# A change to a kernel

A Trainium2 kernel in raw Bass. Each change is traced through the code before it is run; then its result is given, and at the end why.

## The inputs

The reference program's inputs, by name, type and shape:

~~~text
x: float32 [4, 256, 256]
itok_BxS_13_99985: int32 [4, 256]
ctx_2048: float32 [4, 256, 256]
L0_attn_kv_k: float32 [32, 128, 256]
L0_attn_kv_v: float32 [32, 128, 256]
L0_attn_Wq: float32 [256, 256]
L0_attn_Wo: float32 [256, 256]
L0_ffn_gate_w: float32 [64, 256]
L0_ffn_w_gate_up: float32 [64, 352, 256]
L0_ffn_w_down: float32 [64, 256, 176]
L0_ffn_ws_gate_up: float32 [704, 256]
L0_ffn_ws_down: float32 [256, 352]
~~~

## The kernel

This version passes the check below. Parts that the changes do not touch are left out, as marked.

~~~python
import numpy as np
import concourse.bass as bass
from concourse import mybir
from contextlib import ExitStack
F32 = mybir.dt.float32
BF16 = mybir.dt.bfloat16
I32 = mybir.dt.int32
U32 = mybir.dt.uint32
ALU = mybir.AluOpType
ACT = mybir.ActivationFunctionType
AX = mybir.AxisListType
P = 128
T, D = 1024, 256
DC = D // P
QT = T // P
HEADS, HD = 16, 16
KV = 4096
KT = KV // P
# ... lines 19 to 22 left out
ROWS = len(GROUPS) * HD
# ... lines 24 to 26 left out
HALF = 512
PAIRS = QT * KV // 1024
FIRST_PAIRS = 4
STEPS = 2 * KT
# ... lines 31 to 41 stand in the diff
    flat = oT[:, :, :].rearrange("p h t -> p (h t)")
    taken = [0]
    def early(*shape):
        size = int(np.prod(shape))
# ... lines 46 to 66 left out
    vstage = [sb(f"vstage{b}", [P, KT, HD], F32) for b in range(2)]
    vpad = [sb(f"vpad{b}", [P, KT, 32], F32) for b in range(2)]
    weights = sb("weights", [P, 2, 4, T], F32)
    keep = dict(keep, ids=weights[:, 0, 0, :].bitcast(I32), idf=weights[:, 0, 1, :], ge=weights[:, 1, 0:3, :])
    mx4 = sb("mx4", [P, QT, 4], F32)
    mneg = sb("mneg", [P, QT], F32)
    mres = sb("mres", [P, QT], F32)
# ... lines 74 to 80 stand in the diff
    Qb = Mb[:, :, :].rearrange("p a (b n) -> p (a b) n", b=2)
    kparts = nc.dram_tensor("kparts", [3, D, KV], BF16, kind="Internal").ap()
    qparts = nc.dram_tensor("qparts", [3, D, T], BF16, kind="Internal").ap()
    s_x = sem("s_x")
    s_ksrc = [[sem(f"s_ksrc{c}{i}") for i in range(len(ksrc[c]))] for c in range(DC)]
# ... lines 86 to 89 left out
    s_ks = sem("s_ks")
    s_kp = sem("s_kp")
    s_kpo = sem("s_kpo")
# ... lines 93 to 99 stand in the diff
    s_v = sem("s_v")
    s_mx = sem("s_mx")
    s_mred = sem("s_mred")
# ... lines 103 to 106 left out
    s_st = sem("s_st")
# ... lines 108 to 116 left out
    def _(sp):
# ... lines 118 to 130 left out
        def load_stack(h, b):
            row = 0
            for part, n in RUNS:
                rows = slice(row, row + n * HD)
# ... lines 135 to 137 left out
                sp.dma_start(qstack[b][rows, :],
                             qparts[0:n, bass.ds(h * HD, HD), :]).then_inc(s_stack[b], 16)
                row += n * HD
        def load_v(h, b):
            sp.dma_start(vstage[b][:, :, :], a["v"][bass.ds(h, 1), :, :].rearrange("o p n -> p (o n)")
                         .rearrange("p (k d) -> p k d", k=KT)).then_inc(s_vload[b], 16)
# ... lines 144 to 147 left out
        sp.dma_start(keep["ids"][:, :], a["ids"].rearrange("(o t) -> o t", o=1).broadcast_to([P, T])).then_inc(s_ids, 16)
# ... lines 149 to 170 left out
        def head(h, b, stack, v):
# ... lines 172 to 174 left out
            if stack:
                sp.wait_ge(s_st, h * STEPS)
                sp.wait_ge(s_qm, h)
                load_stack(h + AHEAD, (b + AHEAD) % RING)
# ... lines 179 to 188 stand in the diff
            for b in range(RING):
# ... lines 190 to 196 stand in the diff
        order = [0]
        def link(ins):
            order[0] += 1
            ins.then_inc(s_kpo, 1)
            pool.wait_ge(s_kpo, order[0])
        def select(m, compare, base=0, pattern=None, fill=1.0):
            link(nc.gpsimd.affine_select(out=m, in_=m, compare_op=compare, fill=fill, base=base,
                                         pattern=pattern or [[-1, m.shape[1]]], channel_multiplier=1))
# ... lines 205 to 219 left out
        pool.wait_ge(s_zero, 1)
        def pad_v(h, b, nth, waits):
# ... lines 222 to 225 left out
            nc.gpsimd.tensor_tensor(vpad[b][:, :, 0:HD], vstage[b][:, :, :],
                                    zero[:, :].rearrange("p (k d) -> p k d", k=KT), ALU.add).then_inc(s_v, 1)
# ... lines 228 to 239 left out
        pool.sem_inc(s_const, 1)
        for i in range(NCHS[1]):
# ... lines 242 to 244 left out
            src, res, part = ksrc[1][i % 2], kres[1][i % 2], kpart[1][i % 2]
# ... lines 246 to 257 left out
    def _(act):
        for n in range(4):
            act.wait_ge(s_q, n + 1)
            nc.scalar.activation(qpart[:, n, 0, :], Qb[:, n, :], ACT.Copy).then_inc(s_qc, 1)
            act.wait_ge(s_qs, 2 * n + 1)
            nc.scalar.activation(qpart[:, n, 1, :], qres[:, (n % 2) * HALF:(n % 2 + 1) * HALF],
                                 ACT.Copy).then_inc(s_qc, 1)
        for i in range(NCHS[0]):
# ... lines 266 to 268 left out
            nc.scalar.activation(kpart[0][i % 2][:, 0, :], ksrc[0][i][:, :], ACT.Copy).then_inc(s_kc, 1)
            act.wait_ge(s_ks, 2 * i + 1)
            nc.scalar.activation(kpart[0][i % 2][:, 1, :], kres[0][i % 2][:, :], ACT.Copy).then_inc(s_kc, 1)
        def move_rows(h, b):
            act.wait_ge(s_mt, h + 1)
            nc.scalar.activation(qstack[b][ROWS:ROWS + MROWS, :], Sb[ROWS:ROWS + MROWS, :, :]
                                 .rearrange("p a n -> p (a n)"), ACT.Copy).then_inc(s_qm, 1)
        def head(h, b, last):
            for n in range(STEPS):
                kt, half = n // 2, n % 2
                s = kt // 4
                act.wait_ge(s_st, STEPS * h + n + 1)
# ... lines 281 to 286 left out
            for half in range(2):
                act.wait_ge(s_pv, FREE + 4 * SG * (h + 1) - 2 + 2 * half)
                nc.scalar.activation(oT[:, bass.ds(h, 1), half * HALF:(half + 1) * HALF].rearrange("p o n -> p (o n)"),
                                     Ob[:, half, :], ACT.Copy).then_inc(s_ot, 1)
# ... lines 291 to 297 left out
    def _(dve):
        nc.vector.memset(zero[:, :], 0.0).then_inc(s_zero, 1)
# ... lines 300 to 307 left out
        for i in range(NCHS[0]):
            src, res, part = ksrc[0][i], kres[0][i % 2], kpart[0][i % 2]
            dve.wait_ge(s_kc, 2 * i + 1)
            nc.vector.tensor_tensor(res[:, :], src[:, :], part[:, 0, :], ALU.subtract).then_inc(s_ks, 1)
# ... lines 312 to 316 left out
        def link(ins, count):
            ins.then_inc(s_mch, 1)
            dve.wait_ge(s_mch, count)
# ... lines 320 to 342 left out
    def _(pe):
# ... lines 344 to 376 left out
        def head(h, b, nth, left):
            nb = (b + 1) % RING
            pe.wait_ge(s_qm, h + 1)
            for kt in range(KT):
                for half in range(2):
# ... lines 382 to 384 left out
                    nc.tensor.matmul(Sb[:, half, :], kstack[b][:, kt * P:(kt + 1) * P],
                                     qstack[b][:, half * HALF:(half + 1) * HALF], start=True, stop=True
                                     ).then_inc(s_st, 1)
# ... lines 388 to 411 left out
        pe.sem_inc(s_pv, FREE)
        pe.sem_inc(s_ot, 2)
# ... lines 414 to 418 left out
def project_and_experts(nc, ctx, oT, keep):
    sb = lambda name, shape, dt: ctx.enter_context(nc.sbuf_tensor(name, shape, dt))
    sem = lambda name: ctx.enter_context(nc.semaphore(name))
    banks = [ctx.enter_context(nc.psum_tensor(f"bank{i}", [P, 2, HALF], F32)) for i in range(4)]
    x, woT, ctxT, mask, ident = (keep[n] for n in ("x", "woT", "ctxT", "mask", "ident"))
# ... lines 424 to 435 left out
    hid = oT[:, 0:E1 * 2, :].rearrange("p (e f) t -> p e f t", f=2)
# ... lines 437 to 446 left out
    s_sum = sem("s_sum")
# ... lines 448 to 456 left out
    s_y = sem("s_y")
# ... lines 458 to 466 left out
    def _(sp):
        for g in range(4):
            sp.dma_start(den[:, g, :], oT[32 * g + HD:32 * g + HD + 1, :, :]).then_inc(s_den, 16)
# ... lines 470 to 472 left out
    def _(pool):
        for qt in range(QT):
            pool.wait_ge(s_x1T, qt + 1)
            t = slice(qt * P, (qt + 1) * P)
            for e in (2, 3):
                m = mask[:, e, t].rearrange("p (o t) -> p o t", o=1).broadcast_to([P, DC, P])
                nc.gpsimd.tensor_tensor(xm[:, e, :, t], x1T[:, :, t], m, ALU.mult).then_inc(s_xm[1], 1)
                pool.wait_ge(s_xm[1], 2 * qt + e - 1)
    @block.scalar
    def _(act):
# ... lines 483 to 490 left out
        for qt in range(QT):
            act.wait_ge(s_tr, qt + 1)
            nc.scalar.activation(x1T[:, :, qt * P:(qt + 1) * P], banks[2 + qt % 2][:, 0, 0:D]
                                 .rearrange("p (c n) -> p c n", c=DC), ACT.Copy).then_inc(s_x1T, 1)
        for n in range(4 * E1):
# ... lines 496 to 498 left out
            nc.scalar.activation(silu[:, n % 2, :], banks[n % 4][:, 0, :], ACT.Silu).then_inc(s_si, 1)
        root(2)
    @block.vector
    def _(dve):
        order = [0]
        def link(ins):
            order[0] += 1
            ins.then_inc(s_dch, 1)
            dve.wait_ge(s_dch, order[0])
# ... lines 508 to 511 left out
        for g in range(4):
            dve.wait_ge(s_r, g + 1)
            nc.vector.tensor_tensor(att[:, g, :], banks[g][:, :, :].rearrange("p a n -> p (a n)"), att[:, g, :],
                                    ALU.mult).then_inc(s_att, 1)
        def statistics(nth, qt, bank, base):
            nc.vector.tensor_tensor(base, bank, base, ALU.add).then_inc(s_sum, 1)
            dve.wait_ge(s_sum, nth)
            link(nc.vector.bn_stats(stats[:, qt, :], base))
            link(nc.vector.bn_aggr(mv[:, qt, :], stats[:, qt, :]))
        def deviations(nth):
            nc.vector.tensor_scalar(var[:, :], mv[:, :, 1], EPS, None, ALU.add).then_inc(s_var, 1)
            dve.wait_ge(s_std, nth)
            link(nc.vector.reciprocal(rstd[:, :], std[:, :]))
        def normalise(qt, out, base, done):
            nc.vector.tensor_scalar(out, base, mv[:, qt, 0:1], rstd[:, qt:qt + 1], ALU.subtract,
                                    ALU.mult).then_inc(done, 1)
        for qt in range(QT):
# ... lines 529 to 531 left out
        for qt in range(QT):
            normalise(qt, x1[:, qt, :], x[:, qt, :], s_x1)
        for qt in range(QT):
            dve.wait_ge(s_x1T, qt + 1)
            t = slice(qt * P, (qt + 1) * P)
            for e in (0, 1):
                m = mask[:, e, t].rearrange("p (o t) -> p o t", o=1).broadcast_to([P, DC, P])
                nc.vector.tensor_tensor(xm[:, e, :, t], x1T[:, :, t], m, ALU.mult).then_inc(s_xm[0], 1)
        for n, (e, half, f) in enumerate(order_of_z()):
            dve.wait_ge(s_si, n + 1)
            nc.vector.tensor_tensor(hid[:, e, f, half * HALF:(half + 1) * HALF], banks[n % 4][:, 0, :],
                                    silu[:, n % 2, :], ALU.mult).then_inc(s_h, 1)
        dve.wait_ge(s_x1, QT)
        for qt in range(QT):
            dve.wait_ge(s_y, qt + 1)
            statistics(QT + qt + 1, qt, banks[qt % 2][:, 0, 0:D], x1[:, qt, :])
        deviations(2)
        for qt in range(QT):
            normalise(qt, x[:, qt, :], x1[:, qt, :], s_x2)
    @block.tensor
    def _(pe):
# ... lines 553 to 562 left out
                last = nc.tensor.matmul(banks[g][:, half, :], keep["spread"][:, 4 * g:4 * g + 4, :]
                                        .rearrange("h q m -> h (q m)"), rrow[:, half * HALF:(half + 1) * HALF],
                                        start=True, stop=True)
            last.then_inc(s_r, 1)
        pe.wait_ge(s_att, 4)
        for qt in range(QT):
            if qt >= 2:
                pe.wait_ge(s_sum, qt - 1)
# ... lines 571 to 574 left out
        for qt in range(QT):
# ... lines 576 to 592 left out
        for qt in range(QT):
            if qt >= 2:
                pe.wait_ge(s_sum, QT + qt - 1)
            for e in range(E1):
                for f in range(2):
                    last = nc.tensor.matmul(banks[qt % 2][:, 0, 0:D], hid[:, e, f, qt * P:(qt + 1) * P],
                                            ctxT[:, e, f, :], start=(e == 0 and f == 0), stop=(e == E1 - 1 and f == 1))
            last.then_inc(s_y, 1)
NE, FFN, TOPK = 64, 176, 6
FC = FFN // 2
SF = 2 * FFN
# ... lines 604 to 617 stand in the diff
    scores = sb("scores", [P, QT, NE], F32)
# ... lines 619 to 628 stand in the diff
    ends = sb("ends", [P, NE], F32)
# ... lines 630 to 643 stand in the diff
    xgT = [sb(f"xgT{b}", [P, D], F32) for b in range(2)]
# ... lines 645 to 654 stand in the diff
    var = sb("var3", [P, QT], F32)
    std = sb("std3", [P, QT], F32)
    rstd = sb("rstd3", [P, QT], F32)
    A = [pb(f"A{b}", [P, HALF]) for b in range(2)]
# ... lines 659 to 680 stand in the diff
    s_st = sem("m_st")
# ... lines 682 to 687 stand in the diff
    s_xT = sem("m_xT")
    s_gu = sem("m_gu")
    s_si = sem("m_si")
    s_h = sem("m_h")
    s_th = sem("m_th")
# ... lines 693 to 754 stand in the diff
            act.wait_ge(s_tr, qt + 1)
            nc.scalar.activation(x2T[:, :, qt * P:(qt + 1) * P], A[qt % 2][:, 0:D]
# ... lines 757 to 771 stand in the diff
            nc.scalar.activation(xgT[b][:, :], A[b][:, 0:D], ACT.Copy).then_inc(s_xT, 1)
        def gate(n, b):
# ... lines 774 to 800 stand in the diff
        link(nc.vector.tensor_reduce(red[:, 1, :], scores[:, :, :], AX.X, ALU.add))
# ... lines 802 to 874 stand in the diff
        dve.wait_ge(s_std, 1)
        link(nc.vector.reciprocal(rstd[:, :], std[:, :]))
        for qt in range(QT):
            nc.vector.tensor_scalar(acc[:, qt, :], acc[:, qt, :], mv[:, qt, 0:1], rstd[:, qt:qt + 1], ALU.subtract,
                                    ALU.mult).then_inc(s_y, 1)
    @block.tensor
    def _(pe):
        for qt in range(QT):
# ... lines 883 to 938 stand in the diff
            pe.wait_ge(s_xT, n + 1)
            after(pe, s_h, n - 1, n, 2)
            for c in range(DC):
                last = nc.tensor.matmul(G[b][:, 0:2 * FFN], xgT[b][:, c * P:(c + 1) * P],
                                        wgu[r][:, c * 2 * FFN:(c + 1) * 2 * FFN], start=(c == 0), stop=(c == DC - 1))
            last.then_inc(s_gu, 1)
# ... lines 945 to 970 stand in the diff
            return t[tuple(slice(None) for _ in shape)]
        keep = {
            "x": kept("x", [P, QT, D]),
            "woT": kept("woT", [P, 4, D]),
            "ctxT": kept("ctxT", [P, E1, DC, F1]),
            "mask": kept("mask", [P, E1, T], BF16),
            "ident": kept("ident", [P, P]),
# ... lines 978 to 981 left out
            "swd": kept("swd", [FC, SFC, D]),
            "iota": kept("iota", [P, P]),
            "before": kept("before", [P, P], BF16),
            "upto": kept("upto", [NE, NE]),
            "onesb": kept("onesb", [P, P], BF16),
            "onesf": kept("onesf", [P, NE]),
            "s_ld": whole.enter_context(nc.semaphore("s_ld")),
# ... lines 989 to 999 stand in the diff
    from concourse.bass_utils import run_bass_kernel_spmd as run
    chunks = lambda m: np.ascontiguousarray(m.reshape(-1, P, m.shape[1]).transpose(1, 0, 2))
    xs = np.asarray(x).reshape(T, D)
    wo = np.asarray(L0_attn_Wo).T.reshape(4, 4, HD, D)
    wo_pad = np.zeros((4, 4, 32, D), wo.dtype)
    wo_pad[:, :, :HD] = wo
# ... lines 1006 to 1017 left out
    rows = lambda m, p: np.ascontiguousarray(m.transpose(0, 2, 1).reshape(m.shape[0], -1, p, m.shape[1])
# ... lines 1019 to 1031 left out
~~~

## The check

Each version is built for the chip and then run in the instruction-level simulator with its race detector on. The run must end, and the outputs must be finite and agree with the reference within bounds. A version can fail by a data race, a semaphore race, a deadlock, NaN or inf, wrong values, a read of memory that it has not written, or a refusal by the build. The simulator fills memory that was never written with NaN and refuses most reads of bytes that still belong to an earlier tile.

## Change 1, to the kernel above

~~~diff
--- before.py
+++ after.py
@@ -31,11 +31,10 @@
 QUARTER = 256
 SG = KT // 4
 CHS = [1024, 512]
-ZT = 2
 E1 = 4
 F1 = 256
 VOCAB = 12500
-def attention(nc, ctx, a, oT, keep, xs):
+def attention(nc, ctx, a, oT, keep):
     sb = lambda name, shape, dt: ctx.enter_context(nc.sbuf_tensor(name, shape, dt))
     pb = lambda name, shape: ctx.enter_context(nc.psum_tensor(name, shape, F32))
     sem = lambda name: ctx.enter_context(nc.semaphore(name))
@@ -74,7 +73,7 @@
     mres2 = sb("mres2", [P, QT], F32)
     m3 = sb("m3", [P, QT, 3], BF16)
     ident = sb("ident_bf", [P, P], BF16)
-    zero = sb("zero", [P, ZT * D], F32)
+    zero = sb("zero", [P, KT * HD], F32)
     Mb = pb("Mb", [P, 2, 1024])
     Sb = pb("Sb", [P, 2, HALF])
     Ob = pb("Ob", [P, 2, HALF])
@@ -93,7 +92,6 @@
     s_qw = sem("s_qw")
     s_kw = [[sem(f"s_kw{c}{i}") for i in range(2)] for c in range(DC)]
     s_zero = sem("s_zero")
-    s_zf = sem("s_zf")
     s_const = sem("s_const")
     s_stack = [sem(f"s_stack{b}") for b in range(RING)]
     s_vload = [sem(f"s_vload{b}") for b in range(2)]
@@ -179,10 +177,6 @@
         load_stack(AHEAD, AHEAD)
         for name in ("x", "woT", "ctxT", "gateT", "swgu", "swd"):
             sp.dma_start(keep[name], a[name]).then_inc(keep["s_ld"], 16)
-        sp.wait_ge(s_zero, 1)
-        for n in range(TILES // ZT):
-            sp.dma_start(xs[n * ZT * P:(n + 1) * ZT * P, :].rearrange("(p r) d -> p (r d)", r=ZT), zero[:, :]
-                         ).then_inc(s_zf, 16)
         for h in range(1, RING):
             head(h, h, True, True)
         with sp.Fori(1, HEADS // RING - 1) as i:
@@ -190,7 +184,6 @@
                 head(RING * i + b, b, True, True)
         for h in range(HEADS - RING, HEADS):
             head(h, h % RING, h + AHEAD < HEADS, h + 1 < HEADS)
-        sp.wait_ge(s_zf, 16 * (TILES // ZT))
         sp.wait_ge(keep["s_ld"], 6 * 16)
     @block.gpsimd
     def _(pool):
@@ -604,14 +597,20 @@
 SFC = SF // FC
 UNROLL = 4
 TILES = -(-((T * TOPK + NE * (P - 1)) // P) // UNROLL) * UNROLL
+ALL = TILES + UNROLL
 PICKS = QT * TOPK
-GRING = 8
-def mixture(nc, ctx, a, keep, out, xs):
+ROW = D + NE
+FP16 = mybir.dt.float16
+def mixture(nc, ctx, a, keep, out):
     sb = lambda name, shape, dt: ctx.enter_context(nc.sbuf_tensor(name, shape, dt))
     pb = lambda name, shape: ctx.enter_context(nc.psum_tensor(name, shape, F32))
     sem = lambda name: ctx.enter_context(nc.semaphore(name))
     x2, gateT, swgu, swd, ident, iota, before, upto, onesb, onesf = (keep[n] for n in (
         "x", "gateT", "swgu", "swd", "ident", "iota", "before", "upto", "onesb", "onesf"))
+    iota16 = sb("iota16", [P, P], FP16)
+    token = sb("token", [P, QT], F32)
+    spare = sb("spare", [P, 1], F32)
+    zero = sb("zero3", [P, D], F32)
     x2T = sb("x2T", [P, DC, T], F32)
     logits = sb("logits", [P, QT, NE], F32)
     red = sb("red", [P, 4, QT], F32)
@@ -619,10 +618,11 @@
     top = sb("top", [P, QT, 8], F32)
     topi = sb("topi", [P, QT, 8], U32)
     topf = sb("topf", [P, QT, 8], F32)
-    wt = sb("wt", [P, TOPK, QT], F32)
     chosen = sb("chosen", [P, TOPK, QT, NE], F32)
     place = sb("place", [P, TOPK, QT, NE], F32)
     anyj = sb("anyj", [P, QT, NE], BF16)
+    picked = sb("picked", [P, QT, NE], F32)
+    weight = sb("weight", [P, QT, NE], F32)
     filled = sb("filled", [P, NE], I32)
     tilesi = sb("tilesi", [P, NE], I32)
     tiles = sb("tiles", [P, NE], F32)
@@ -630,14 +630,25 @@
     base = sb("base", [P, NE], F32)
     where = sb("where", [P, QT, NE], F32)
     slotf = sb("slotf", [P, PICKS], F32)
-    slots = sb("slots", [P, PICKS], I32)
-    cfill = sb("cfill", [NE, 1], I32)
-    ctile = sb("ctile", [NE, 1], I32)
+    sloti = sb("sloti", [P, 3, PICKS], I32)
+    rowf = sb("rowf", [P, PICKS], F32)
+    tilef = sb("tilef", [P, PICKS], F32)
+    is_row = sb("is_row", [P, PICKS, P], FP16)
+    is_tile = sb("is_tile", [P, PICKS, ALL], FP16)
+    cfill = sb("cfill", [NE, 2], I32)
     ctilef = sb("ctilef", [NE, 1], F32)
     cend = sb("cend", [NE, 1], F32)
-    past = sb("past", [NE, TILES], F32)
-    owner = sb("owner", [1, TILES], I32)
-    xg = [sb(f"xg{r}", [P, D], F32) for r in range(UNROLL)]
+    past = sb("past", [NE, ALL], F32)
+    owner = sb("owner", [1, ALL], I32)
+    lastf = sb("lastf", [1, 1], F32)
+    rounds = sb("rounds", [1, 2], I32)
+    found = sb("found", [P, ALL], F32)
+    empty = sb("empty", [P, ALL], F32)
+    source = sb("source", [P, ALL], I32)
+    target = sb("target", [P, ALL], I32)
+    src = [sb(f"src{r}", [P, 1], I32) for r in range(UNROLL)]
+    dst = [sb(f"dst{r}", [P, 1], I32) for r in range(UNROLL)]
+    xg = [sb(f"xg{r}", [P, ROW], F32) for r in range(UNROLL)]
     wgu = [sb(f"wgu{r}", [P, DC * 2 * FFN], F32) for r in range(UNROLL)]
     wd = [sb(f"wd{r}", [FC, 2 * D], F32) for r in range(UNROLL)]
     yt = [sb(f"yt{r}", [P, D], F32) for r in range(UNROLL)]
@@ -645,10 +656,10 @@
     silu = [sb(f"silu{b}", [P, FFN], F32) for b in range(2)]
     hid = [sb(f"hid{b}", [P, FFN], F32) for b in range(2)]
     hidT = [sb(f"hidT{b}", [FC, 2 * P], F32) for b in range(2)]
-    ssilu = sb("ssilu", [P, SF], F32)
-    shid = sb("shid", [P, SF], F32)
+    ssilu = [sb(f"ssilu{b}", [P, SF], F32) for b in range(2)]
+    sup = [sb(f"sup{b}", [P, SF], F32) for b in range(2)]
+    shid = [sb(f"shid{b}", [P, SF], F32) for b in range(2)]
     shidT = sb("shidT", [FC, SFC * P], F32)
-    back = [sb(f"back{r}", [P, D], F32) for r in range(GRING)]
     acc = sb("acc", [P, QT, D], F32)
     stats = sb("stats3", [P, QT, 6], F32)
     mv = sb("mv3", [P, QT, 2], F32)
@@ -659,22 +670,32 @@
     G = [pb(f"G{b}", [P, HALF]) for b in range(2)]
     H = [pb(f"H{b}", [P, HALF]) for b in range(2)]
     Y = [pb(f"Y{b}", [P, HALF]) for b in range(2)]
-    ys = nc.dram_tensor("ys", [TILES * P, D], F32, kind="Internal").ap()
+    count_row, count_col, end_col = A[1][:, 0:NE], A[1][0:NE, NE:NE + 1], A[1][0:NE, NE + 1:NE + 2]
+    owner_row, found_at = A[1][0:1, P:P + ALL], A[1][:, 2 * P:2 * P + ALL]
+    SHARED = [(G[0], G[1]), (H[1], A[0])]
+    rows = nc.dram_tensor("rows", [T, ROW], F32, kind="Internal").ap()
+    sums = nc.dram_tensor("sums", [T + P, D], F32, kind="Internal").ap()
+    by_tile = lambda m: m.rearrange("(q p) d -> p q d", p=P)
+    s_po = sem("m_po")
+    s_pc = sem("m_pc")
     s_ch = sem("m_ch")
+    s_xd = sem("m_xd")
     s_tr = sem("m_tr")
     s_x2T = sem("m_x2T")
     s_lg = sem("m_lg")
     s_sub = sem("m_sub")
     s_ex = sem("m_ex")
     s_any = sem("m_any")
+    s_wt = sem("m_wt")
     s_rank = sem("m_rank")
     s_ct = sem("m_ct")
     s_ce = sem("m_ce")
     s_past = sem("m_past")
     s_ow = sem("m_ow")
     s_row = sem("m_row")
-    s_slot = sem("m_slot")
-    s_sc = sem("m_sc")
+    s_oh = sem("m_oh")
+    s_fd = sem("m_fd")
+    s_idx = sem("m_idx")
     s_sg = sem("m_sg")
     s_ss = sem("m_ss")
     s_sh = sem("m_sh")
@@ -682,6 +703,9 @@
     s_shT = sem("m_shT")
     s_sy = sem("m_sy")
     s_acc = sem("m_acc")
+    s_sum = sem("m_sum")
+    s_src = sem("m_src")
+    s_dst = sem("m_dst")
     s_xg = [sem(f"m_xg{r}") for r in range(UNROLL)]
     s_w = [sem(f"m_w{r}") for r in range(UNROLL)]
     s_tx = sem("m_tx")
@@ -693,62 +717,113 @@
     s_hT = sem("m_hT")
     s_dn = sem("m_dn")
     s_yc = sem("m_yc")
-    s_sto = [sem(f"m_sto{r}") for r in range(UNROLL)]
-    s_bk = [sem(f"m_bk{r}") for r in range(GRING)]
+    s_add = sem("m_add")
+    s_go = sem("m_go")
+    s_all = sem("m_all")
+    s_back = [sem(f"m_back{b}") for b in range(2)]
     s_var, s_std, s_y, s_out = sem("m_var"), sem("m_std"), sem("m_y"), sem("m_out")
     block = ctx.enter_context(nc.Block())
     ROUNDS = TILES // UNROLL
+    LEAST = T * TOPK // P // UNROLL
     def steps(engine, step):
+        engine.wait_ge(s_row, 2)
+        used = engine.value_load(rounds[0:1, 1:2], min_val=LEAST, max_val=ROUNDS)
         for r in range(UNROLL):
-            step(r, r, False)
-        with engine.Fori(1, ROUNDS - 1) as i:
-            for r in range(UNROLL):
-                step(UNROLL * i + r, r, False)
-        for r in range(UNROLL):
-            step(UNROLL * (ROUNDS - 1) + r, r, True)
+            step(r, r)
+        with engine.Fori(1, ROUNDS) as i:
+            with engine.If(i < used):
+                for r in range(UNROLL):
+                    step(UNROLL * i + r, r)
+        return used
     def round_of(n, r):
-        return n // UNROLL + 1 if isinstance(n, int) else (n - r) // UNROLL + 1
+        return (n - r) // UNROLL + 1
     def after(engine, s, value, n, first):
         if not (isinstance(n, int) and n < first):
             engine.wait_ge(s, value)
     @block.sync
     def _(sp):
-        sp.wait_ge(s_row, 1)
+        sp.dma_start(by_tile(rows[:, 0:D]), x2).then_inc(s_xd, 16)
+        sp.wait_ge(s_wt, 1)
+        sp.dma_start(by_tile(rows[:, D:ROW]), weight[:, :, :]).then_inc(s_xd, 16)
+        sp.wait_ge(s_row, 2)
         def load_weights(n, r):
             e = sp.value_load(owner[0:1, bass.ds(n, 1)], min_val=0, max_val=NE - 1)
             sp.dma_start(wgu[r][:, :], a["wgu"][bass.ds(e, 1), :, :].rearrange("o p n -> p (o n)")).then_inc(s_w[r], 16)
             sp.dma_start(wd[r][:, :], a["wd"][bass.ds(e, 1), :, :].rearrange("o p n -> p (o n)")).then_inc(s_w[r], 16)
-        def load_rows(n, r):
-            sp.dma_start(xg[r][:, :], xs[bass.ds(n * P, P), :]).then_inc(s_xg[r], 16)
         for r in range(UNROLL):
             load_weights(r, r)
-        sp.wait_ge(s_sc, 16 * PICKS)
+        sp.wait_ge(s_acc, QT)
+        sp.dma_start(by_tile(sums[0:T, :]), acc[:, :, :]).then_inc(s_sum, 16)
+        sp.wait_ge(s_pc, 1)
+        sp.dma_start(sums[T:T + P, :], zero[:, :]).then_inc(s_sum, 16)
+        def step(n, r):
+            sp.wait_ge(s_dn, n + 1)
+            sp.sem_inc(s_all, 1)
+            load_weights(n + UNROLL, r)
+        used = steps(sp, step)
         for r in range(UNROLL):
-            load_rows(r, r)
-        def step(n, r, last):
-            if not last:
-                sp.wait_ge(s_dn, n + 1)
-                load_weights(n + UNROLL, r)
-                load_rows(n + UNROLL, r)
-            sp.wait_ge(s_yc, n + 1)
-            sp.dma_start(ys[bass.ds(n * P, P), :], yt[r][:, :]).then_inc(s_sto[r], 16)
-        steps(sp, step)
-        sp.wait_ge(s_y, QT)
-        sp.dma_start(out, acc[:, :, :]).then_inc(s_out, 16)
-        sp.wait_ge(s_out, 16)
+            sp.wait_ge(s_w[r], 32 * (used + 1))
+            sp.sem_inc(s_all, 1)
+            sp.wait_ge(s_xg[r], 16 * (used + 1))
+            sp.sem_inc(s_all, 1)
+        sp.wait_ge(s_add, 16 * UNROLL * used)
+        sp.sem_inc(s_all, 1)
+        sp.wait_ge(s_sum, 32)
+        for b in range(2):
+            q = slice(b * QT // 2, (b + 1) * QT // 2)
+            sp.dma_start(acc[:, q, :], by_tile(sums[0:T, :])[:, q, :]).then_inc(s_back[b], 16)
+        for b in range(2):
+            q = slice(b * QT // 2, (b + 1) * QT // 2)
+            sp.wait_ge(s_y, (b + 1) * QT // 2)
+            sp.dma_start(out[:, q, :], acc[:, q, :]).then_inc(s_out, 16)
+        sp.wait_ge(s_out, 32)
     @block.gpsimd
     def _(pool):
-        pool.wait_ge(s_slot, 1)
-        for n in range(PICKS):
-            nc.gpsimd.indirect_dma_start(xs, bass.IndirectOffsetOnAxis(ap=slots[:, n:n + 1], axis=0), x2[:, n % QT, :],
-                                         None).then_inc(s_sc, 16)
+        order = [0]
+        def link(ins):
+            order[0] += 1
+            ins.then_inc(s_po, 1)
+            pool.wait_ge(s_po, order[0])
+        link(nc.gpsimd.iota(iota16[:, :], [[1, P]], base=0, channel_multiplier=0, allow_small_or_imprecise_dtypes=True))
+        link(nc.gpsimd.iota(token[:, :], [[P, QT]], base=1, channel_multiplier=1, allow_small_or_imprecise_dtypes=True))
+        link(nc.gpsimd.iota(spare[:, :], [[0, 1]], base=T + 1, channel_multiplier=1, allow_small_or_imprecise_dtypes=True))
+        link(nc.gpsimd.memset(zero[:, :], 0.0))
+        pool.sem_inc(s_pc, 1)
+        def shared(qt):
+            b = qt % 2
+            pool.wait_ge(s_ss, 2 * (qt + 1))
+            if qt >= 2:
+                pool.wait_ge(s_st, qt - 1)
+            nc.gpsimd.tensor_tensor(shid[b][:, :], ssilu[b][:, :], sup[b][:, :], ALU.mult).then_inc(s_sh, 1)
+            pool.wait_ge(s_sh, qt + 1)
+        for qt in range(5):
+            shared(qt)
+        pool.wait_ge(s_any, 1)
+        link(nc.gpsimd.tensor_tensor(picked[:, :, :], scores[:, :, :], anyj[:, :, :], ALU.mult))
+        nc.gpsimd.tensor_tensor(weight[:, :, :], picked[:, :, :], red[:, 3, :].rearrange("p (q o) -> p q o", o=1)
+                                .broadcast_to([P, QT, NE]), ALU.mult).then_inc(s_wt, 1)
+        pool.wait_ge(s_wt, 1)
+        for qt in range(5, QT):
+            shared(qt)
+        def gather(r):
+            nc.gpsimd.indirect_dma_start(xg[r][:, :], None, rows, bass.IndirectOffsetOnAxis(ap=src[r][:, :], axis=0)
+                                         ).then_inc(s_xg[r], 16)
+        pool.wait_ge(s_xd, 32)
         for r in range(UNROLL):
-            pool.wait_ge(s_sto[r], 16 * ROUNDS)
-        for n in range(PICKS):
-            if n >= GRING:
-                pool.wait_ge(s_acc, QT + n - GRING + 1)
-            nc.gpsimd.indirect_dma_start(back[n % GRING][:, :], None, ys,
-                                         bass.IndirectOffsetOnAxis(ap=slots[:, n:n + 1], axis=0)).then_inc(s_bk[n % GRING], 16)
+            pool.wait_ge(s_src, r + 1)
+            gather(r)
+        pool.wait_ge(s_sum, 32)
+        def step(n, r):
+            pool.wait_ge(s_yc, n + 1)
+            pool.wait_ge(s_dst, n + 1)
+            after(pool, s_add, 16 * n, n, 1)
+            pool.sem_inc(s_go, 1)
+            nc.gpsimd.indirect_dma_start(sums, bass.IndirectOffsetOnAxis(ap=dst[r][:, :], axis=0), yt[r][:, :], None,
+                                         compute_op=ALU.add).then_inc(s_add, 16)
+            pool.wait_ge(s_src, n + UNROLL + 1)
+            pool.sem_inc(s_go, 1)
+            gather(r)
+        steps(pool, step)
     @block.scalar
     def _(act):
         for qt in range(QT):
@@ -757,15 +832,30 @@
                                  .rearrange("p (c n) -> p c n", c=DC), ACT.Copy).then_inc(s_x2T, 1)
         act.wait_ge(s_sub, 1)
         nc.scalar.activation(scores[:, :, :], logits[:, :, :], ACT.Exp).then_inc(s_ex, 1)
-        for qt in range(QT):
+        def shared_gate(qt):
+            b = qt % 2
+            gate, up = SHARED[b]
             act.wait_ge(s_sg, 2 * qt + 1)
-            if qt >= 1:
-                act.wait_ge(s_sh, qt)
-            nc.scalar.activation(ssilu[:, :], G[0][:, 0:SF], ACT.Silu).then_inc(s_ss, 1)
+            if qt >= 2:
+                act.wait_ge(s_sh, qt - 1)
+            nc.scalar.activation(ssilu[b][:, :], gate[:, 0:SF], ACT.Silu).then_inc(s_ss, 1)
+            act.wait_ge(s_sg, 2 * qt + 2)
+            nc.scalar.activation(sup[b][:, :], up[:, 0:SF], ACT.Copy).then_inc(s_ss, 1)
+        shared_gate(0)
+        for qt in range(QT):
+            if qt + 1 < QT:
+                shared_gate(qt + 1)
             act.wait_ge(s_st, qt + 1)
             if qt >= 1:
                 act.wait_ge(s_sy, qt)
             nc.scalar.activation(shidT[:, :], H[0][0:FC, :], ACT.Copy).then_inc(s_shT, 1)
+            act.wait_ge(s_sy, qt + 1)
+            nc.scalar.activation(acc[:, qt, :], Y[0][:, 0:D], ACT.Copy).then_inc(s_acc, 1)
+        def put_source(n, r):
+            nc.scalar.activation(src[r][:, :], source[:, bass.ds(n, 1)], ACT.Copy).then_inc(s_src, 1)
+        def put_target(n, r):
+            after(act, s_add, 16 * (n - UNROLL + 1), n, UNROLL)
+            nc.scalar.activation(dst[r][:, :], target[:, bass.ds(n, 1)], ACT.Copy).then_inc(s_dst, 1)
         def move(n, b):
             act.wait_ge(s_tx, n + 1)
             after(act, s_gu, n - 1, n, 2)
@@ -774,27 +864,33 @@
             act.wait_ge(s_gu, n + 1)
             after(act, s_h, n - 1, n, 2)
             nc.scalar.activation(silu[b][:, :], G[b][:, 0:FFN], ACT.Silu).then_inc(s_si, 1)
+        act.wait_ge(s_idx, 1)
+        for r in range(UNROLL):
+            put_source(r, r)
         move(0, 0)
         move(1, 1)
         gate(0, 0)
-        def step(n, r, last):
-            if not (last and r == UNROLL - 1):
-                gate(n + 1, (r + 1) % 2)
-            if not (last and r >= UNROLL - 2):
-                move(n + 2, r % 2)
+        def step(n, r):
+            gate(n + 1, (r + 1) % 2)
+            move(n + 2, r % 2)
+            put_target(n, r)
+            act.wait_ge(s_xg[r], 16 * round_of(n, r))
+            act.wait_ge(s_yc, n + 1)
+            put_source(n + UNROLL, r)
         steps(act, step)
         act.wait_ge(s_var, 1)
         nc.scalar.activation(std[:, :], var[:, :], ACT.Sqrt).then_inc(s_std, 1)
     @block.vector
     def _(dve):
         order = [0]
-        def link(ins):
+        def link(ins, wait=True):
             order[0] += 1
             ins.then_inc(s_ch, 1)
-            dve.wait_ge(s_ch, order[0])
+            if wait:
+                dve.wait_ge(s_ch, order[0])
         spread = lambda v: v.rearrange("p (q o) -> p q o", o=1).broadcast_to([P, QT, NE])
         dve.wait_ge(s_lg, 1)
-        lg = Y[0][:, :].rearrange("p (q e) -> p q e", e=NE)
+        lg = Y[1][:, :].rearrange("p (q e) -> p q e", e=NE)
         link(nc.vector.tensor_reduce(red[:, 0, :], lg, AX.X, ALU.max))
         nc.vector.tensor_tensor(logits[:, :, :], lg, spread(red[:, 0, :]), ALU.subtract).then_inc(s_sub, 1)
         dve.wait_ge(s_ex, 1)
@@ -802,73 +898,77 @@
         link(nc.vector.reciprocal(red[:, 2, :], red[:, 1, :]))
         link(nc.vector.tensor_tensor(scores[:, :, :], scores[:, :, :], spread(red[:, 2, :]), ALU.mult))
         for qt in range(QT):
-            link(nc.vector.max(top[:, qt, :], scores[:, qt, :]))
-            link(nc.vector.max_index(topi[:, qt, :], top[:, qt, :], scores[:, qt, :]))
+            link(nc.vector.max(top[:, qt, :], scores[:, qt, :]), wait=(qt == QT - 1))
+        for qt in range(QT):
+            link(nc.vector.max_index(topi[:, qt, :], top[:, qt, :], scores[:, qt, :]), wait=(qt == QT - 1))
         link(nc.vector.tensor_copy(topf[:, :, :], topi[:, :, :]))
         experts = iota[:, 0:NE].rearrange("p (o e) -> p o e", o=1).broadcast_to([P, QT, NE])
         for j in range(TOPK):
-            link(nc.vector.tensor_tensor(chosen[:, j, :, :], experts, spread(topf[:, :, j]), ALU.is_equal))
-        nc.vector.tensor_reduce(anyj[:, :, :], chosen[:, :, :, :].rearrange("p j q e -> p (q e) j"), AX.X,
-                                ALU.max).then_inc(s_any, 1)
+            link(nc.vector.tensor_tensor(chosen[:, j, :, :], experts, spread(topf[:, :, j]), ALU.is_equal),
+                 wait=(j == TOPK - 1))
         link(nc.vector.tensor_reduce(red[:, 0, :], top[:, :, 0:TOPK], AX.X, ALU.add))
         link(nc.vector.tensor_scalar(red[:, 1, :], red[:, 0, :], 1e-20, None, ALU.add))
         link(nc.vector.reciprocal(red[:, 3, :], red[:, 1, :]))
-        link(nc.vector.tensor_tensor(wt[:, :, :], top[:, :, 0:TOPK].rearrange("p q j -> p j q"),
-                                     red[:, 3, :].rearrange("p (o q) -> p o q", o=1).broadcast_to([P, TOPK, QT]),
-                                     ALU.mult))
+        nc.vector.tensor_reduce(anyj[:, :, :], chosen[:, :, :, :].rearrange("p j q e -> p (q e) j"), AX.X,
+                                ALU.max).then_inc(s_any, 1)
         dve.wait_ge(s_rank, 1)
-        link(nc.vector.tensor_scalar(cfill[:, :], H[0][0:NE, 0:1], float(P - 1), None, ALU.add))
-        link(nc.vector.tensor_scalar(ctile[:, :], cfill[:, :], 7, None, ALU.logical_shift_right))
-        nc.vector.tensor_copy(ctilef[:, :], ctile[:, :]).then_inc(s_ct, 1)
-        link(nc.vector.tensor_scalar(filled[:, :], G[1][:, 0:NE], float(P - 1), None, ALU.add))
+        link(nc.vector.tensor_scalar(cfill[:, 0:1], count_col, float(P - 1), None, ALU.add))
+        link(nc.vector.tensor_scalar(cfill[:, 1:2], cfill[:, 0:1], 7, None, ALU.logical_shift_right))
+        nc.vector.tensor_copy(ctilef[:, :], cfill[:, 1:2]).then_inc(s_ct, 1)
+        link(nc.vector.tensor_scalar(filled[:, :], count_row, float(P - 1), None, ALU.add))
         link(nc.vector.tensor_scalar(tilesi[:, :], filled[:, :], 7, None, ALU.logical_shift_right))
         link(nc.vector.tensor_copy(tiles[:, :], tilesi[:, :]))
-        link(nc.vector.tensor_tensor_scan(ends[:, :], onesf[:, :], tiles[:, :], 0.0, ALU.mult, ALU.add))
+        link(nc.vector.tensor_tensor_scan(ends[:, :], onesf, tiles[:, :], 0.0, ALU.mult, ALU.add))
         link(nc.vector.tensor_tensor(base[:, :], ends[:, :], tiles[:, :], ALU.subtract))
         link(nc.vector.tensor_scalar(base[:, :], base[:, :], float(P), None, ALU.mult))
-        link(nc.vector.tensor_tensor(where[:, :, :], Y[1][:, :].rearrange("p (q e) -> p q e", e=NE),
-                                     base[:, :].rearrange("p (o e) -> p o e", o=1).broadcast_to([P, QT, NE]), ALU.add))
+        dve.wait_ge(s_ce, 1)
+        link(nc.vector.tensor_copy(cend[:, :], end_col))
+        nc.vector.tensor_scalar(past[:, :], iota[0:NE, 0:ALL], cend[:, 0:1], None, ALU.is_ge).then_inc(s_past, 1)
+        link(nc.vector.tensor_tensor(where[:, :, :], lg, base[:, :].rearrange("p (o e) -> p o e", o=1)
+                                     .broadcast_to([P, QT, NE]), ALU.add))
+        link(nc.vector.tensor_scalar(rounds[0:1, 0:1], ends[0:1, NE - 1:NE], float(UNROLL - 1), None, ALU.add))
+        nc.vector.tensor_scalar(rounds[0:1, 1:2], rounds[0:1, 0:1], 2, None, ALU.logical_shift_right).then_inc(s_row, 1)
+        dve.wait_ge(s_ow, 1)
+        nc.vector.tensor_scalar(owner[:, :], owner_row, float(NE - 1), None, ALU.min).then_inc(s_row, 1)
         for j in range(TOPK):
-            link(nc.vector.tensor_tensor(place[:, j, :, :], chosen[:, j, :, :], where[:, :, :], ALU.mult))
+            link(nc.vector.tensor_tensor(place[:, j, :, :], chosen[:, j, :, :], where[:, :, :], ALU.mult),
+                 wait=(j == TOPK - 1))
         link(nc.vector.tensor_reduce(slotf[:, :], place[:, :, :, :].rearrange("p j q e -> p (j q) e"), AX.X, ALU.add))
-        nc.vector.tensor_copy(slots[:, :], slotf[:, :]).then_inc(s_slot, 1)
-        dve.wait_ge(s_ce, 1)
-        link(nc.vector.tensor_copy(cend[:, :], H[0][0:NE, 1:2]))
-        nc.vector.tensor_scalar(past[:, :], iota[0:NE, 0:TILES], cend[:, 0:1], None, ALU.is_ge).then_inc(s_past, 1)
-        dve.wait_ge(s_ow, 1)
-        nc.vector.tensor_scalar(owner[:, :], H[0][0:1, P:P + TILES], float(NE - 1), None, ALU.min).then_inc(s_row, 1)
-        for qt in range(QT):
-            dve.wait_ge(s_ss, qt + 1)
-            dve.wait_ge(s_sg, 2 * qt + 2)
-            if qt >= 1:
-                dve.wait_ge(s_st, qt)
-            nc.vector.tensor_tensor(shid[:, :], G[1][:, 0:SF], ssilu[:, :], ALU.mult).then_inc(s_sh, 1)
-            dve.wait_ge(s_sy, qt + 1)
-            nc.vector.tensor_tensor(acc[:, qt, :], Y[0][:, 0:D], x2[:, qt, :], ALU.add).then_inc(s_acc, 1)
+        link(nc.vector.tensor_copy(sloti[:, 0, :], slotf[:, :]))
+        link(nc.vector.tensor_scalar(sloti[:, 1, :], sloti[:, 0, :], P - 1, None, ALU.bitwise_and), wait=False)
+        link(nc.vector.tensor_scalar(sloti[:, 2, :], sloti[:, 0, :], 7, None, ALU.logical_shift_right))
+        link(nc.vector.tensor_copy(rowf[:, :], sloti[:, 1, :]), wait=False)
+        link(nc.vector.tensor_copy(tilef[:, :], sloti[:, 2, :]))
+        dve.wait_ge(s_pc, 1)
+        for n in range(PICKS):
+            nc.vector.tensor_scalar(is_row[:, n, :], iota16[:, :], rowf[:, n:n + 1], None, ALU.is_equal).then_inc(s_oh, 1)
+            nc.vector.tensor_scalar(is_tile[:, n, :], iota16[:, 0:ALL], tilef[:, n:n + 1], token[:, n % QT:n % QT + 1],
+                                    ALU.is_equal, ALU.mult).then_inc(s_oh, 1)
+        dve.wait_ge(s_fd, 1)
+        link(nc.vector.tensor_copy(found[:, :], found_at))
+        link(nc.vector.tensor_scalar(source[:, :], found[:, :], -1.0, 0.0, ALU.add, ALU.max), wait=False)
+        link(nc.vector.tensor_scalar(empty[:, :], found[:, :], 0.0, spare[:, 0:1], ALU.is_equal, ALU.mult))
+        nc.vector.scalar_tensor_tensor(out=target[:, :], in0=found[:, :], scalar=-1.0, in1=empty[:, :], op0=ALU.add,
+                                       op1=ALU.add).then_inc(s_idx, 1)
         def multiply(n, b):
             dve.wait_ge(s_si, n + 1)
             after(dve, s_th, n - 1, n, 2)
             nc.vector.tensor_tensor(hid[b][:, :], G[b][:, FFN:2 * FFN], silu[b][:, :], ALU.mult).then_inc(s_h, 1)
         multiply(0, 0)
-        def step(n, r, last):
+        def step(n, r):
             b = r % 2
+            e = dve.value_load(owner[0:1, bass.ds(n, 1)], min_val=0, max_val=NE - 1)
             dve.wait_ge(s_th, n + 1)
             after(dve, s_dn, n - 1, n, 2)
             nc.vector.tensor_copy(hidT[b][:, :], H[b][0:FC, 0:2 * P]).then_inc(s_hT, 1)
-            if not (last and r == UNROLL - 1):
-                multiply(n + 1, (r + 1) % 2)
+            multiply(n + 1, (r + 1) % 2)
             dve.wait_ge(s_dn, n + 1)
-            after(dve, s_sto[r], 16 * (round_of(n, r) - 1), n, UNROLL)
-            nc.vector.tensor_copy(yt[r][:, :], Y[b][:, 0:D]).then_inc(s_yc, 1)
+            after(dve, s_add, 16 * (n - UNROLL + 1), n, UNROLL)
+            nc.vector.tensor_scalar(yt[r][:, :], Y[b][:, 0:D], xg[r][:, bass.ds(D + e, 1)], None, ALU.mult
+                                    ).then_inc(s_yc, 1)
         steps(dve, step)
-        for n in range(PICKS):
-            j, qt = n // QT, n % QT
-            dve.wait_ge(s_bk[n % GRING], 16 * (n // GRING + 1))
-            dve.wait_ge(s_acc, n + 1)
-            nc.vector.scalar_tensor_tensor(out=acc[:, qt, :], in0=back[n % GRING][:, :], scalar=wt[:, j, qt:qt + 1],
-                                           in1=acc[:, qt, :], op0=ALU.mult, op1=ALU.add).then_inc(s_acc, 1)
-        dve.wait_ge(s_acc, QT + PICKS)
-        for qt in range(QT):
+        for qt in range(QT):
+            dve.wait_ge(s_back[qt // (QT // 2)], 16)
             link(nc.vector.bn_stats(stats[:, qt, :], acc[:, qt, :]))
             link(nc.vector.bn_aggr(mv[:, qt, :], stats[:, qt, :]))
         nc.vector.tensor_scalar(var[:, :], mv[:, :, 1], EPS, None, ALU.add).then_inc(s_var, 1)
@@ -883,56 +983,74 @@
             if qt >= 2:
                 pe.wait_ge(s_x2T, qt - 1)
             for c in range(DC):
-                last = nc.tensor.transpose(A[qt % 2][:, c * P:(c + 1) * P], x2[:, qt, c * P:(c + 1) * P], ident[:, :])
+                last = nc.tensor.transpose(A[qt % 2][:, c * P:(c + 1) * P], x2[:, qt, c * P:(c + 1) * P], ident)
             last.then_inc(s_tr, 1)
         pe.wait_ge(s_x2T, QT)
         for qt in range(QT):
             for c in range(DC):
-                last = nc.tensor.matmul(Y[0][:, qt * NE:(qt + 1) * NE], x2T[:, c, qt * P:(qt + 1) * P],
+                last = nc.tensor.matmul(Y[1][:, qt * NE:(qt + 1) * NE], x2T[:, c, qt * P:(qt + 1) * P],
                                         gateT[:, c, :], start=(c == 0), stop=(c == DC - 1))
         last.then_inc(s_lg, 1)
-        pe.wait_ge(s_any, 1)
-        for qt in range(QT):
-            for s in range(qt + 1):
-                nc.tensor.matmul(Y[1][:, qt * NE:(qt + 1) * NE], (before if s == qt else onesb)[:, :], anyj[:, s, :],
-                                 start=(s == 0), stop=(s == qt))
-        for s in range(QT):
-            nc.tensor.matmul(G[1][:, 0:NE], onesb[:, :], anyj[:, s, :], start=(s == 0), stop=(s == QT - 1))
-        for s in range(QT):
-            last = nc.tensor.matmul(H[0][0:NE, 0:1], anyj[:, s, :], onesb[:, 0:1], start=(s == 0), stop=(s == QT - 1))
-        last.then_inc(s_rank, 1)
-        pe.wait_ge(s_ct, 1)
-        nc.tensor.matmul(H[0][0:NE, 1:2], upto[:, :], ctilef[:, :], start=True, stop=True).then_inc(s_ce, 1)
-        pe.wait_ge(s_past, 1)
-        nc.tensor.matmul(H[0][0:1, P:P + TILES], onesf[0:NE, 0:1], past[:, :], start=True, stop=True).then_inc(s_ow, 1)
-        pe.wait_ge(s_row, 1)
-        for qt in range(QT):
-            if qt >= 1:
-                pe.wait_ge(s_sh, qt)
+        def shared_gate(qt):
+            if qt >= 2:
+                pe.wait_ge(s_ss, 2 * (qt - 1))
             for w in range(2):
                 for c in range(DC):
-                    last = nc.tensor.matmul(G[w][:, 0:SF], x2T[:, c, qt * P:(qt + 1) * P], swgu[:, c, w * SF:(w + 1) * SF],
-                                            start=(c == 0), stop=(c == DC - 1))
+                    last = nc.tensor.matmul(SHARED[qt % 2][w][:, 0:SF], x2T[:, c, qt * P:(qt + 1) * P],
+                                            swgu[:, c, w * SF:(w + 1) * SF], start=(c == 0), stop=(c == DC - 1))
                 last.then_inc(s_sg, 1)
+        def shared_rest(qt):
             pe.wait_ge(s_sh, qt + 1)
             if qt >= 1:
                 pe.wait_ge(s_shT, qt)
             for f in range(SFC):
-                last = nc.tensor.transpose(H[0][0:FC, f * P:(f + 1) * P], shid[:, f * FC:(f + 1) * FC], ident[:, :])
+                last = nc.tensor.transpose(H[0][0:FC, f * P:(f + 1) * P], shid[qt % 2][:, f * FC:(f + 1) * FC], ident)
             last.then_inc(s_st, 1)
-            pe.wait_ge(s_shT, qt + 1)
             if qt >= 1:
                 pe.wait_ge(s_acc, qt)
+            for c in range(DC):
+                nc.tensor.matmul(Y[0][:, c * P:(c + 1) * P], x2T[:, c, qt * P:(qt + 1) * P], ident,
+                                 start=(c == 0), stop=False, skip_group_check=True)
+            pe.wait_ge(s_shT, qt + 1)
             for f in range(SFC):
                 last = nc.tensor.matmul(Y[0][:, 0:D], shidT[:, f * P:(f + 1) * P], swd[:, f, :],
-                                        start=(f == 0), stop=(f == SFC - 1))
+                                        start=False, stop=(f == SFC - 1), skip_group_check=True)
             last.then_inc(s_sy, 1)
+        def ranks():
+            pe.wait_ge(s_any, 1)
+            for qt in range(QT):
+                for s in range(qt + 1):
+                    nc.tensor.matmul(Y[1][:, qt * NE:(qt + 1) * NE], before if s == qt else onesb, anyj[:, s, :],
+                                     start=(s == 0), stop=(s == qt))
+            for s in range(QT):
+                nc.tensor.matmul(count_row, onesb, anyj[:, s, :], start=(s == 0), stop=(s == QT - 1))
+            for s in range(QT):
+                last = nc.tensor.matmul(count_col, anyj[:, s, :], onesb[:, 0:1], start=(s == 0), stop=(s == QT - 1))
+            last.then_inc(s_rank, 1)
+        shared_gate(0)
+        for qt in range(QT):
+            if qt + 1 < QT:
+                shared_gate(qt + 1)
+            shared_rest(qt)
+            if qt == 3:
+                ranks()
+            if qt == 4:
+                pe.wait_ge(s_ct, 1)
+                nc.tensor.matmul(end_col, upto, ctilef[:, :], start=True, stop=True).then_inc(s_ce, 1)
+            if qt == 5:
+                pe.wait_ge(s_past, 1)
+                nc.tensor.matmul(owner_row, onesf[0:NE, 0:1], past[:, :], start=True, stop=True).then_inc(s_ow, 1)
+        for n in range(PICKS):
+            pe.wait_ge(s_oh, 2 * (n + 1))
+            last = nc.tensor.matmul(found_at, is_row[:, n, :], is_tile[:, n, :], start=(n == 0), stop=(n == PICKS - 1))
+        last.then_inc(s_fd, 1)
         pe.wait_ge(s_acc, QT)
+        pe.wait_ge(s_idx, 1)
         def turn_rows(n, r, b):
             pe.wait_ge(s_xg[r], 16 * round_of(n, r))
             after(pe, s_xT, n - 1, n, 2)
             for c in range(DC):
-                last = nc.tensor.transpose(A[b][:, c * P:(c + 1) * P], xg[r][:, c * P:(c + 1) * P], ident[:, :])
+                last = nc.tensor.transpose(A[b][:, c * P:(c + 1) * P], xg[r][:, c * P:(c + 1) * P], ident)
             last.then_inc(s_tx, 1)
         def gate_up(n, r, b):
             pe.wait_ge(s_w[r], 32 * round_of(n, r))
@@ -945,26 +1063,24 @@
         turn_rows(0, 0, 0)
         turn_rows(1, 1, 1)
         gate_up(0, 0, 0)
-        def step(n, r, last_round):
+        def step(n, r):
             b = r % 2
             pe.wait_ge(s_h, n + 1)
             after(pe, s_hT, n - 1, n, 2)
             for f in range(2):
-                last = nc.tensor.transpose(H[b][0:FC, f * P:(f + 1) * P], hid[b][:, f * FC:(f + 1) * FC], ident[:, :])
+                last = nc.tensor.transpose(H[b][0:FC, f * P:(f + 1) * P], hid[b][:, f * FC:(f + 1) * FC], ident)
             last.then_inc(s_th, 1)
-            if not (last_round and r == UNROLL - 1):
-                gate_up(n + 1, (r + 1) % UNROLL, (r + 1) % 2)
+            r1, r2 = (r + 1) % UNROLL, (r + 2) % UNROLL
+            gate_up(n + 1, r1, (r + 1) % 2)
+            turn_rows(n + 2, r2, b)
             pe.wait_ge(s_hT, n + 1)
             after(pe, s_yc, n - 1, n, 2)
             for f in range(2):
                 last = nc.tensor.matmul(Y[b][:, 0:D], hidT[b][:, f * P:(f + 1) * P], wd[r][:, f * D:(f + 1) * D],
                                         start=(f == 0), stop=(f == 1))
             last.then_inc(s_dn, 1)
-            if not (last_round and r >= UNROLL - 2):
-                turn_rows(n + 2, (r + 2) % UNROLL, b)
         steps(pe, step)
 def program(nc, a, out):
-    xs = nc.dram_tensor("xs", [TILES * P, D], F32, kind="Internal").ap()
     with ExitStack() as whole:
         def kept(name, shape, dt=F32):
             t = whole.enter_context(nc.sbuf_tensor(name, shape, dt))
@@ -989,11 +1105,11 @@
         }
         with nc.sbuf_tensor("oT", [P, HEADS, T], F32) as oT:
             with ExitStack() as ctx:
-                attention(nc, ctx, a, oT, keep, xs)
+                attention(nc, ctx, a, oT, keep)
             with ExitStack() as ctx:
                 project_and_experts(nc, ctx, oT, keep)
         with ExitStack() as ctx:
-            mixture(nc, ctx, a, keep, out, xs)
+            mixture(nc, ctx, a, keep, out)
 def kernel(x, itok_BxS_13_99985, ctx_2048, L0_attn_kv_k, L0_attn_kv_v, L0_attn_Wq, L0_attn_Wo, L0_ffn_gate_w,
            L0_ffn_w_gate_up, L0_ffn_w_down, L0_ffn_ws_gate_up, L0_ffn_ws_down):
     import concourse.bacc as bacc
~~~

### Trace

1. Hunks in order.
- Attention: `ZT`, `s_zf`, the `xs` zero fill and its waits go; `zero` becomes `[P, KT * HD]`.
- Mixture buffers: `ALL`, `ROW`, fp16 one-hots, `source`/`target`, `src`/`dst`, wider `xg`, doubled `ssilu`/`sup`/`shid`. `back`, `slots` and `wt` go.
- PSUM: the counts, the end column and the owner row move to `A[1]`; shared expert uses `SHARED = [(G0,G1),(H1,A0)]`; logits move to `Y[1]`.
- DRAM: `rows` and `sums` replace `xs` and `ys`.
- `steps`: the trip count is read at run time; `Fori` holds an `If`.
- SP, Pool, ACT, DVE, PE bodies: gather and scatter-add per tile; `acc` moves to ACT; shared product moves to Pool.
- `program`: `xs` goes.

2. Attention. `ZT * D` = 512 and `KT * HD` = 32*16 = 512, so `zero` keeps its size. The Pool's `pool.wait_ge(s_zero, 1)` stays. The removed `s_zf` wait covered only the `xs` fill, and no `xs` remains.

3. Sizes. (6144+8128)//128 = 111, so `TILES` = 112, `ALL` = 116, `ROUNDS` = 28, `LEAST` = 12, `PICKS` = 48. In `A[1]`: counts 0:64, column 64, end 65, owner 128:244, found 256:372, all inside 512. `SF` = 352 fits a bank. The mixture's own SBUF tensors come to about 130 KB per partition (`chosen`+`place` 24576, one-hots 23424, weights 19456, shared 8448); printed kept tensors add about 41 KB. That is far below 208 KiB.

4. Shared expert start. PE `shared_gate(2)` waits `s_ss >= 2`, both ACT reads for qt 0. ACT writing `ssilu[0]` for qt 2 waits `s_sh >= 1`. Pool writing `shid[0]` for qt 2 waits `s_st >= 1`, the transpose of qt 0. Last trip qt 7: gate issued at loop 6, Pool waits `s_ss` 16, `s_st` 6. Buffers are guarded.

5. Can these engines block? Pool does shared 0..4, then waits `s_any`; DVE reaches `s_any` needing only `s_lg` and `s_ex`. PE reaches `ranks()` after qt 3, needing `s_sh` 4. At qt 4 it needs `s_sh` 5, which precedes the Pool's `s_any` wait. At qt 5 it needs Pool `shared(5)`. No cycle.

6. `Y[0]`. The identity matmul with `start=(c == 0)` clears the bank's bits; c=1 has start False and finds clear bits in columns 128:256, so it overwrites. The down matmuls then add over set bits. The Trainium skill gives this per-bank clearing. The result is x2 plus the shared expert, so dropping `x2` from the DVE add is made good. `pe.wait_ge(s_acc, qt)` protects the earlier read.

7. `A[1]` reuse. PE waited `s_x2T` QT before `ranks()`. DVE reads `count_col`, linked, before `s_ct`. Is `count_row` read before PE writes the bank again? `nc.vector.tensor_copy(ctilef...).then_inc(s_ct, 1)` precedes `filled`, which reads `A[1][:, 0:64]`. PE at qt 4 waits only `s_ct` and writes `A[1][0:64, 65]`. No semaphore orders these two. The bytes are disjoint, yet bank and quadrants 0 and 1 coincide, and the Trainium skill's PSUM page says such overlap in time is a collision.

8. How near in time? After `s_rank`, DVE needs three tiny ops and then `filled`. PE must run `shared_gate(5)`, four fp32 matmuls of 352 columns, and `shared_rest(4)`, with a round trip through ACT. The read should be over microseconds before. It fails only if the detector judges banks without time.

9. Other `A[1]` pairs: `cend` is linked before `s_past`, so owner's write is ordered. The owner read precedes DVE's `s_oh` increments on its strict FIFO before `found_at` starts. `found` is copied and linked before `s_idx`; `turn_rows(1)` writes `A[1]` after `pe.wait_ge(s_idx, 1)`. The ranks overwrite `Y[1]` after `s_any`, by when both logit reads are finished through `s_ex`.

10. Values. Token numbers reach 1024, exact in fp16. Each slot has one pick, so `found` is the token plus 1 or 0. `source` = max(found-1,0). An empty slot gives target -1 + (1025+p) = 1024+p, within `T + P` rows and unique in one scatter. `rows` is fully written, 320 columns, before `pool.wait_ge(s_xd, 32)`. `sums` is fully written before `s_sum` 32. `weight` is score × chosen × 1/sum; DVE's `xg[r][:, bass.ds(D + e, 1)]` picks the tile's expert. `red[:, 3, :]` is linked before `s_any`.

11. `wait=False` links. `max` for 8 qt then a wait on the last; `max_index` follows. `sloti` 1 and 2 are independent, and the later wait counts both. `source` precedes `empty`, whose wait covers it before `s_idx`.

12. Step 0. Pool waits `s_yc` 1, `s_dst` 1, scatters, waits `s_src` 5, gathers tile 4 into `xg[0]`. ACT wrote `src[0]` only after `s_xg[0]` 16 and `s_yc` 1, so the first gather has consumed its index and DVE has read the weight column. PE's transposes precede `s_dn` 1 and so `s_yc` 1.

13. Middle, n=20, r=0. `dst[0]` and `yt[0]` wait `s_add` 16*17 = 272, scatter 16 finished. Scatter 20 waits `s_add` 320, so one scatter is in flight and accumulation is ordered. PE `turn_rows(22)` needs the gather issued in Pool step 18, which depends on `s_yc` 19 and ACT step 18; no cycle with PE step 20. `A[0]` waits `s_xT` 21.

14. Last, used=28: n=111 reads source column and owner index 115, inside 116. PE looks ahead to 112 and 113, both loaded. SP waits `s_w[r]` and `s_xg[r]` for used+1 rounds, and `s_add` 64*used. Total tiles 48..111 give rounds 12..28, matching the bounds. All engines load the same `rounds` after `s_row` 2.

15. Tail. `acc` is reloaded after `s_sum` and `s_add`, each half on its own `s_back[b]`; DVE waits 16 of the right one. `s_y` at 4 and 8 gates the two output stores, ended by `s_out` 32.

16. Operands. GpSimd touches only SBUF: ACT copies `up` into `sup` first. Scatter-add issues from GpSimd, as accumulation requires. Pointer scalar pairs are both fp32. The Trainium skill does not say how a run-time offset for a pointer scalar is accepted by the builder.

17. Weighing: no certain fault was found. The riskiest new access is the scatter-add into `sums`, closed by `after(pool, s_add, 16 * n, n, 1)`. The remaining doubt is step 7's unordered sharing of bank `A[1]`, disjoint in bytes and far apart in expected time. The forecast is a pass, with a data race as the alternative.

Verdict before the run: it passes the check (chance of passing: 70 in 100).

### Result

The version failed with a data race.

~~~text
PsumBankConflict: PSUM bank conflict (core 0): PE WRITE(A1) and the earlier DVE READ(A1) both use PSUM bank 1, partitions 0-31, and nothing orders them: the earlier instruction is DVE instruction #772 and engine PE is only synchronized with DVE instructions through #771.
Prior Instruction I-9104 : DVE TensorScalarPtr out=[dt.int32@filled_set:[[64, 128], [1, 64]]] in=[dt.float32@A1_set:[[512, 128], [1, 64]], 127] op0=AluOpType.add reverse0=False op1=AluOpType.bypass reverse1=False apply_transpose=False is_tensor_scalar_addr=False is_scalar_tensor_tensor=False is_tensor_tensor_scan=False negate_second_output=False  update:S[m_ch]++1
Current Instruction I-9741 :  PE Matmult wait:S[m_ct]>=1 out=[dt.float32@A1_set+65:[[512, 64], [1, 1]]] in=[dt.float32@ctilef_set:[[1, 64], [1, 1]], dt.float32@upto_set:[[64, 64], [1, 64]]] start_tensor_calc=True stop_tensor_calc=True tile_size=(64, 64) tile_position=(0, 0)  update:S[m_ce]++1
~~~

## Trying a fix

Step 7 found this fault: DVE #772 is the `filled` read of `A1`; I-9741, PE's `end_col` write at `A1_set+65`, waits only `m_ct` 1, given by #771. The read must complete before `s_ct` rises; swapping the two DVE lines supplies that without another semaphore.

~~~diff
--- before.py
+++ after.py
@@ -915,6 +915,6 @@
         link(nc.vector.tensor_scalar(cfill[:, 0:1], count_col, float(P - 1), None, ALU.add))
         link(nc.vector.tensor_scalar(cfill[:, 1:2], cfill[:, 0:1], 7, None, ALU.logical_shift_right))
+        link(nc.vector.tensor_scalar(filled[:, :], count_row, float(P - 1), None, ALU.add))
         nc.vector.tensor_copy(ctilef[:, :], cfill[:, 1:2]).then_inc(s_ct, 1)
-        link(nc.vector.tensor_scalar(filled[:, :], count_row, float(P - 1), None, ALU.add))
         link(nc.vector.tensor_scalar(tilesi[:, :], filled[:, :], 7, None, ALU.logical_shift_right))
         link(nc.vector.tensor_copy(tiles[:, :], tilesi[:, :]))
~~~

The `filled` read is now linked and waited on before the copy that raises `s_ct`, so both count reads precede PE's `end_col` write. `s_ct` needs nothing new from PE, and no semaphore total changes, so no deadlock appears. The later `A[1]` writes are ordered by `s_past`, `s_oh` and `s_idx`. The remaining risk is a second fault in the run-time loop or the indirect DMAs, which the first stop could have hidden. Chance of passing: 84 in 100.

The patched version passed the check.

The run confirms the missing order: with the `filled` read ahead of the `s_ct` increment, the check passes; the patched version was not run on a chip. The patch cures the fault. It puts one more linked op before `s_ct`, so the `ctilef` copy, which needs nothing from `filled`, now waits for it. PE could instead wait for the read just before `end_col`, through a semaphore that the `filled` op raises.

## Why change 1 failed

The deciding rule is the Trainium skill's: guard PSUM by bank × quadrant, not by address. Overlapping accesses raise `PSUM_COLLISION` and can corrupt the read; on a chip, harm here is possible but unproved.

Before the change `filled` read `G[1]` while PE wrote its column result into `H[0]`, another bank. PE next wrote `G[1]` only after `pe.wait_ge(s_row, 1)`, which DVE raised after that read.

The trace in hindsight. The forecast was wrong, though step 7 found the exact pair. Step 8 then set it aside with an estimate, "over microseconds before", and step 17 called it merely a remaining doubt.

The estimate measured nothing, and no printed line turns PE's intervening work into an order on the DVE read. None of `s_ss`, `s_sh`, `s_shT` and `s_acc`, which PE awaits there, is raised by DVE. The stated check runs a race detector and counts as a race what nothing orders, so the missing wait alone decided the case.

Step 9 closed the other `A[1]` pairs by the orders it named. Step 7's pair had no such line and should have been ranked as certain. In step 3, the kept tensors whose shapes are printed come to about 35 KB per partition; its 41 KB needs `gateT` and `swgu` too, whose lines are left out. Its conclusion that SBUF suffices does not turn on this.

To carry over. When a change packs several small results into one PSUM bank, check that every access of another engine to that bank is ordered, by a wait or a chain of waits, with each PE write that touches the same 32-partition quadrants of it; disjoint columns and an expected time gap supply no order.
